# A change to a kernel

A Trainium2 kernel in raw Bass. Each change is traced through the code before it is run; then its result is given, and at the end why.

## The inputs

From the reference program:

~~~python
kernel_name = 'mk_flamingo_gated_d1_seqx_r4_573a83'
~~~

The reference program's inputs, by name, type and shape:

~~~text
x: float32 [16, 128, 256]
ctx_1024: float32 [16, 128, 256]
g_xattn: float32 [1]
g_ffn: float32 [1]
L0_xattn_Wq: float32 [256, 256]
L0_xattn_bq: float32 [256]
L0_xattn_Wk: float32 [256, 256]
L0_xattn_bk: float32 [256]
L0_xattn_Wv: float32 [256, 256]
L0_xattn_bv: float32 [256]
L0_xattn_Wo: float32 [256, 256]
L0_xattn_bo: float32 [256]
L0_ffn_Wg: float32 [256, 16]
L0_ffn_W1: float32 [16, 256, 512]
L0_ffn_b1: float32 [16, 512]
L0_ffn_W11: float32 [16, 256, 512]
L0_ffn_b11: float32 [16, 512]
L0_ffn_W2: float32 [16, 512, 256]
L0_ffn_b2: float32 [16, 256]
L0_ffn_Ws1: float32 [256, 1024]
L0_ffn_bs1: float32 [1024]
L0_ffn_Ws11: float32 [256, 1024]
L0_ffn_bs11: float32 [1024]
L0_ffn_Ws2: float32 [1024, 256]
L0_ffn_bs2: float32 [256]
~~~

## The kernel

This version passes the check below. Parts that the changes do not touch are left out, as marked.

~~~python
from contextlib import ExitStack
import concourse.bass as bass
from concourse import mybir
P = 128
F32 = mybir.dt.float32
F32R = mybir.dt.float32r
I32 = mybir.dt.int32
U32 = mybir.dt.uint32
ALU = mybir.AluOpType
ACT = mybir.ActivationFunctionType
AX = mybir.AxisListType
TILES = 16
D = 256
DC = D // P
CTX = 128
NH = 16
DH = D // NH
HG = P // DH
RT = 2
RH = HG // RT
CW = 2 * DH
E = 16
HID = 512
HC = HID // P
SHID = 1024
SC = SHID // P
HALVES = SHID // HID
EPS = 1e-5
SCALE = DH ** -0.5
PAIRS = TILES // 2
UNITS = 4
TOKENS = TILES * P
TOPK = 2
BLOCKS = (TOPK * TOKENS + E * (P - 1)) // P
ROWS = BLOCKS * P
# ... lines 36 to 41 stand in the diff
UCOLS = 2 * DC * HID
DCOLS = HC * D
BCOLS = 2 * HID + D
ZROWS = WSLOTS * DCOLS // D
ZDMAS = -(-BLOCKS // ZROWS)
GROUP = 4
PIECES = 2 * (PAIRS - 4)
GATHERS = 8
NEXT_PIECES = 4
PAD = TILES // 2
EARLY = 2 * (PAIRS - 1)
WARM = 10
ROUNDED = 3
WR = 3 * DC * D
C_ID, C_TRI, C_ONE, C_HM = 0, P, 2 * P, 3 * P
C_IE = C_HM + HG
C_IB = C_IE + E
C_IT = C_IB + BLOCKS
CONSTS = C_IT + TILES
B_Q, B_K, B_V, B_S1, B_S11 = 0, DC, 2 * DC, 3 * DC, 3 * DC + SC
BIASES = 3 * DC + 2 * SC
def flamingo_layer(nc, x, ctx_t, attn_w, col_bias, bo, g_xattn, g_ffn, w_gate, up_w, down_w, expert_bias,
                   bs2, consts, out):
    es = ExitStack()
    with es:
        def sb(name, shape, dt=F32):
            return es.enter_context(nc.sbuf_tensor(name, shape, dt))
        def sem(name):
            return es.enter_context(nc.semaphore(name))
        sorted_x = nc.dram_tensor("sorted_x", (ROWS, D), F32, kind="Internal").ap()
        sorted_y = nc.dram_tensor("sorted_y", (ROWS, D), F32, kind="Internal").ap()
        big = es.enter_context(nc.psum_tensor("big", [P, 2, 2, 512], F32))
        mid = es.enter_context(nc.psum_tensor("mid", [P, 2, 512], F32))
        work = es.enter_context(nc.psum_tensor("work", [P, 512], F32))
        last = es.enter_context(nc.psum_tensor("last", [P, 512], F32))
        const = sb("const", [P, CONSTS])
        ident = const[:, C_ID:C_ID + P]
# ... lines 79 to 88 left out
        dring = sb("dring", [P, WSLOTS, DCOLS])
        with nc.sbuf_tensor("bring", [P, WSLOTS, BCOLS], F32) as whole:
            bring = whole
        ctx_r = sb("ctx_r", [P, 2, 2, DC * 2 * CTX], F32R)
        sb("bring_rest", [P, WSLOTS * BCOLS - 4 * DC * 2 * CTX])
# ... lines 94 to 109 left out
        blk_f = sb("blk_f", [P, BLOCKS])
        blk_item = sb("blk_item", [P, BLOCKS], I32)
# ... lines 112 to 134 left out
        gshT = part(2 * HC * 512).rearrange("p (s c n) -> p s c n", s=2, c=HC)
        sil = part(2 * 512).rearrange("p (s n) -> p s n", s=2)
        rt = part(4 * TILES * E).rearrange("p (i n) -> p i n", i=4)
        blk_cmp = part(BLOCKS * E).rearrange("p (b e) -> p b e", e=E)
        taken[0] -= (4 * TILES + BLOCKS) * E
        blocks_at = taken[0]
        hb1 = part(2 * HID).rearrange("p (s n) -> p s n", s=2)
        hb11 = part(2 * HID).rearrange("p (s n) -> p s n", s=2)
        gg = part(2 * HID).rearrange("p (s n) -> p s n", s=2)
        gT = part(2 * HID).rearrange("p (s c n) -> p s c n", s=2, c=HC)
        xs = part(XBUFS * D).rearrange("p (s n) -> p s n", s=XBUFS)
        ysb = part(2 * D).rearrange("p (s n) -> p s n", s=2)
# ... lines 147 to 154 left out
        last_bank = (last, work, mid[:, 0, :], mid[:, 1, :])
        first_bank = (work, last, mid[:, 0, :], mid[:, 1, :])
        raw_first = dring[:, 1:WSLOTS, :].rearrange("p s n -> p (s n)")
# ... lines 158 to 195 left out
        xsT_ready = sem("xsT_ready")
# ... lines 197 to 247 left out
        scores_ready = sem("scores_ready")
        negmax_ready = sem("negmax_ready")
        exps_done = sem("exps_done")
        rinv_ready = sem("rinv_ready")
        probs_ready = sem("probs_ready")
        upper_ready = sem("upper_ready")
        pt_ready = sem("pt_ready")
        pt_copied = sem("pt_copied")
        av_ready = sem("av_ready")
        heads_copied = sem("heads_copied")
        o_ps = sem("o_ps")
        o_taken = sem("o_taken")
        xf_ready = sem("xf_ready")
        xf_kept = sem("xf_kept")
        lg_ps = sem("lg_ps")
        lg_taken = sem("lg_taken")
        choice_ready = sem("choice_ready")
        choice_kept = sem("choice_kept")
        onehots_ready = sem("onehots_ready")
        rank_ps = sem("rank_ps")
        totals_ps = sem("totals_ps")
        rank_taken = sem("rank_taken")
        table_ready = sem("table_ready")
        pos_ready = sem("pos_ready")
        gate_exp_in = sem("gate_exp_in")
        gate_exp = sem("gate_exp")
        scattered = sem("scattered")
        w_even = sem("w_even")
        w_odd = sem("w_odd")
        xs0_loaded = sem("xs0_loaded")
        xs1_loaded = sem("xs1_loaded")
        xs2_loaded = sem("xs2_loaded")
# ... lines 280 to 285 stand in the diff
        s_ready = sem("s_ready")
        g_ready = sem("g_ready")
        gt_ps = sem("gt_ps")
        down_ps = sem("down_ps")
        y_ready = sem("y_ready")
        y_st_even = sem("y_st_even")
        y_st_odd = sem("y_st_odd")
        sh_ps = sem("sh_ps")
        silu_ready = sem("silu_ready")
        gsh_ready = sem("gsh_ready")
        z_ps = sem("z_ps")
        z_taken = sem("z_taken")
        bs2_added = sem("bs2_added")
        bs2_ready = sem("bs2_ready")
        gathered_0 = sem("gathered_0")
        gathered_4 = sem("gathered_4")
        gathered_8 = sem("gathered_8")
        gathered_12 = sem("gathered_12")
        gathered = (gathered_0, gathered_4, gathered_8, gathered_12)
        combined = sem("combined")
        gates_ready = sem("gates_ready")
        stored = sem("stored")
        def chunk_used(engine, n):
            h, c = divmod(n, HC)
            if c == HC - 1:
                engine.wait_ge(z_ps, TILES + GROUP * (h + 1))
            else:
                engine.wait_ge(gs_used, (HC - 1) * h + c + 1)
        block = es.enter_context(nc.Block())
        LAST = PAIRS - 1
        @block.sync
        def _(sp):
# ... lines 318 to 332 left out
            def load_down(i):
                done = w_odd if i % 2 else w_even
                sp.dma_start(dring[:, i % WSLOTS, :], down_w[i]).then_inc(done, 16)
                if 0 < i <= E:
                    sp.dma_start(bring[:, i % WSLOTS, :], expert_bias[i - 1].partition_broadcast(P)).then_inc(done, 16)
            sp.wait_ge(exps_done, 1)
            sp.wait_ge(xs_zero, 1)
            for r in range(0, BLOCKS, ZROWS):
                n = min(ZROWS, BLOCKS - r)
                sp.dma_start(sorted_x[r * P:(r + n) * P, :].rearrange("(p t) n -> p t n", p=P),
                             dring[:, :, :].rearrange("p s (t n) -> p (s t) n", n=D)[:, 0:n, :]).then_inc(zeroed, 16)
# ... lines 344 to 352 left out
            with sp.Fori(0, LAST - 1) as j:
# ... lines 354 to 367 left out
            for b in range(XBUFS):
                sp.dma_start(xs[:, b, :], sorted_x[b * P:(b + 1) * P, :]).then_inc(xs_loaded[b], 16)
            sp.wait_ge(table_ready, 1)
            for i in range(3, ITEMS):
# ... lines 372 to 376 left out
                else:
                    end = sp.value_load(blk_end[0:1, bass.ds(i - WSLOTS - 1, 1)], min_val=1, max_val=BLOCKS)
                    sp.wait_ge(y_ready, end)
# ... lines 380 to 385 left out
        def _(pe):
            mm, tr = nc.tensor.matmul, nc.tensor.transpose
            def project_xnT(j, bank=work):
                pe.wait_ge(xn_ready, 2 * j + 2)
                for b in range(2):
                    for c in range(DC):
                        i = tr(bank[:, (2 * c + b) * P:(2 * c + b + 1) * P], xn[:, b, c * P:(c + 1) * P], ident)
                i.then_inc(xnT_ps, 1)
            def project(w, src, done, bank):
                for m in range(DC):
                    for c in range(DC):
                        i = mm(bank[:, m * 2 * P:(m + 1) * 2 * P], wqkvo[:, w, c, m * P:(m + 1) * P], src[:, c, :],
# ... lines 398 to 401 left out
            def project_rounded(w, hi, lo, done):
                for m in range(DC):
                    for c in range(DC):
                        bank = work[:, m * 2 * P:(m + 1) * 2 * P]
                        w_hi, w_lo = wr_hi[:, w, c, m * P:(m + 1) * P], wr_lo[:, w, c, m * P:(m + 1) * P]
                        mm(bank, w_hi, hi[:, c, :], start=(c == 0), stop=False)
                        mm(bank, w_hi, lo[:, c, :], start=False, stop=False)
                        i = mm(bank, w_lo, hi[:, c, :], start=False, stop=(c == DC - 1))
                i.then_inc(done, 1)
            def project_k(j, slot=0):
# ... lines 412 to 414 left out
                else:
                    pe.wait_ge(ctx_loaded, 16 * j + 16)
                    project(1, ctxT_1 if j == 1 else ctxT, k_ps, work)
            def project_q(j, bank=work):
# ... lines 419 to 423 left out
            def project_v(j, bank=work, halves=range(2), slot=0):
                src = ctxT_1 if isinstance(j, int) and j == 1 else ctxT
                for b in halves:
                    for c in range(DC):
                        o, rows = bank[:, b * D:(b + 1) * D], slice(b * CTX, (b + 1) * CTX)
                        if rounded(j):
                            mm(o, ctx_hi[slot][:, c, rows], wr_hi[:, 2, c, :], start=(c == 0), stop=False)
                            mm(o, ctx_hi[slot][:, c, rows], wr_lo[:, 2, c, :], start=False, stop=False)
                            i = mm(o, ctx_lo[slot][:, c, rows], wr_hi[:, 2, c, :], start=False, stop=(c == DC - 1))
                        else:
                            i = mm(o, src[:, c, rows], wqkvo[:, 2, c, :], start=(c == 0), stop=(c == DC - 1))
                if 1 in halves:
                    i.then_inc(v_ps, 1)
            def scores(j, u):
# ... lines 438 to 444 left out
                for r in range(RT):
                    strip = slice(r * P // RT, (r + 1) * P // RT)
                    i = mm(big[:, u % 2, r, :], qT[strip, m, b * P:(b + 1) * P],
                           kblk[strip, u % 2, :, :].rearrange("p h k -> p (h k)"), start=True, stop=True)
                i.then_inc(scores_ready, 1)
            def transpose_probs(j, u):
# ... lines 451 to 454 left out
                for g in range(2):
                    if not (isinstance(n, int) and n < 1):
                        pe.wait_ge(pt_copied, 2 * n - 1 + g)
                    for h in range(4):
                        i = tr(mid[:, g, h * P:(h + 1) * P], probs[:, u % 2, 4 * g + h, :], ident)
                    i.then_inc(pt_ready, 1)
            def weigh_values(j, u, slot):
# ... lines 462 to 466 left out
                for half in range(2):
                    for s in range(P // CW):
                        h = 2 * s + half
                        i = mm(last[s * CW:(s + 1) * CW, 0:P], vpad[:, slot, u, h, :], pT[:, h // 4, h % 4, :],
                               start=(half == 0), stop=(half == 1))
                i.then_inc(av_ready, 1)
            def project_out(j, b, bank=work):
                pe.wait_ge(heads_copied, 4 * j + 2 * b + 2)
                for m in range(DC):
                    i = mm(bank[:, 0:D], outT[:, 2 * b + m, :], wqkvo[:, 3, m, :], start=(m == 0), stop=(m == DC - 1))
                i.then_inc(o_ps, 1)
            def transpose_xf(j):
                pe.wait_ge(xf_ready, 2 * j + 2)
                for b in range(2):
                    for c in range(DC):
                        i = tr(work[:, (2 * c + b) * P:(2 * c + b + 1) * P], xfs[:, b, c * P:(c + 1) * P], ident)
                i.then_inc(xfT_ps, 1)
            def router(j):
                pe.wait_ge(xfT_ready, j + 1)
                for b in range(2):
                    for c in range(DC):
                        i = mm(work[:, b * P:(b + 1) * P], xfT[:, c, b * P:(b + 1) * P], wg_pad[:, c, :],
                               start=(c == 0), stop=(c == DC - 1))
                i.then_inc(lg_ps, 1)
            def pair(j, slot, ahead, ahead2, behind):
                for u in range(UNITS):
# ... lines 493 to 500 left out
                    elif ahead:
                        scores(j + 1, u - 2)
                    if behind and u == 1:
                        pe.wait_ge(kT_ready, DC * j + 2 * DC) if ahead else pe.wait_ge(o_taken, 2 * j - 1)
# ... lines 505 to 508 left out
                    if ahead and behind and u == 2:
# ... lines 510 to 515 left out
                    if ahead and u == 0:
                        pe.wait_ge(o_taken, 2 * j - 1) if behind else pe.wait_ge(xnT_ready, j + 2)
                        project_k(j + 1, 1 - slot)
                    if ahead and u == 1:
                        pe.wait_ge(o_taken, 2 * j) if behind else pe.wait_ge(kT_ready, DC * j + 2 * DC)
                        project_q(j + 1)
                    if behind and u == 2:
                        pe.wait_ge(v_copied, j + 2) if ahead else pe.wait_ge(o_taken, 2 * j)
# ... lines 524 to 530 left out
            for n in range(WARM):
                mm(work[:, 0:PAD * E], zeros, zeros, start=True, stop=True)
            pe.wait_ge(ident_loaded, 16)
            project_xnT(0, mid[:, 0, :])
# ... lines 535 to 539 left out
            project_v(0, mid[:, 1, :], [0])
            scores(0, 0)
            scores(0, 1)
            project_v(0, mid[:, 1, :], [1])
# ... lines 544 to 552 left out
            with pe.Fori(1, LAST // 2) as i:
# ... lines 554 to 557 left out
            def shared_up(s, c, halves=range(2)):
                h, g = divmod(s, TILES // GROUP)
                n = HC * s + c
# ... lines 561 to 565 left out
                for w in halves:
                    for k in range(DC):
                        o = (w * DC + k) * HID + c * P
                        w_hi, w_lo = u_hi[:, slot, o:o + P], u_lo[:, slot, o:o + P]
                        mm(big[:, c % 2, w, :], w_hi, x_hi[k], start=(k == 0), stop=False)
                        mm(big[:, c % 2, w, :], w_hi, x_lo[k], start=False, stop=False)
                        i = mm(big[:, c % 2, w, :], w_lo, x_hi[k], start=False, stop=(k == DC - 1))
                if 1 in halves:
                    i.then_inc(sh_ps, 1)
            def shared_ups(s):
                for c in range(HC):
                    shared_up(s, c)
            def shared_down(s, tiles=range(GROUP)):
                slot = (ITEMS - 1) % WSLOTS if s >= TILES // GROUP else 0
                for t in tiles:
# ... lines 581 to 583 left out
                    for c in range(HC):
                        if t == 0:
                            pe.wait_ge(gsh_ready, HC * s + c + 1)
                        i = mm(first_bank[t][:, 0:D], gshT[:, s % 2, c, t * P:(t + 1) * P], dring[:, slot, c * D:(c + 1) * D],
                               start=(c == 0), stop=(c == HC - 1))
# ... lines 589 to 591 left out
            project_out(LAST, 1, last)
            pe.wait_ge(split_done, 1)
            pe.wait_ge(xfT_kept, 2)
            shared_up(0, 0)
            shared_up(0, 1, [0])
            pe.wait_ge(o_taken, 2 * LAST + 2)
            transpose_xf(LAST)
            shared_up(0, 1, [1])
            router(LAST)
            shared_up(0, 2)
            pe.wait_ge(onehots_ready, 1)
            mm(mid[:, 1, 0:E], const[:, C_ONE:C_ONE + P], run[:, 0, PAD + TILES - 1, :], start=True, stop=True).then_inc(totals_ps, 1)
            mm(mid[:, 0, 0:E], const[:, C_TRI:C_TRI + P], run[:, 0, PAD + TILES - 1, :], start=True, stop=True).then_inc(rank_ps, 1)
            shared_up(0, 3)
            pe.wait_ge(xfT_kept, 4)
            shared_up(1, 0)
            shared_up(1, 1)
            shared_up(1, 2)
            shared_up(1, 3)
            pe.wait_ge(w_even, 32)
            pe.wait_ge(rank_taken, 1)
            shared_down(0)
            pe.wait_ge(xfT_kept, PAIRS)
            shared_ups(2)
            shared_down(1)
            shared_ups(3)
            shared_down(2)
            def item_of(b):
                return pe.value_load(blk_item[0:1, bass.ds(b, 1)], min_val=1, max_val=E)
            def transpose_rows(b, q, bank=work):
                pe.wait_ge(xs_loaded[q], 4 * (b - q) + 16)
                if not (isinstance(b, int) and b <= 1):
                    pe.wait_ge(xsT_ready, b)
# ... lines 625 to 630 stand in the diff
                pe.wait_ge(split_done, pe.snap(item + 1))
                pe.wait_ge(w_even, pe.snap(32 * (item // 2) + 32))
                pe.wait_ge(w_odd, pe.snap(32 * ((item + 1) // 2)))
                pe.wait_ge(xsT_ready, b + 1)
                if not (isinstance(b, int) and b < 2):
                    pe.wait_ge(h_taken, b - 1)
                for w in range(2):
                    for k in range(DC):
                        o = (w * DC + k) * HID
                        x_hi, x_lo = xsT_hi[:, p, k * P:(k + 1) * P], xsT_lo[:, p, k * P:(k + 1) * P]
# ... lines 641 to 647 stand in the diff
                    pe.wait_ge(gT_ready, b)
                for c in range(HC):
                    i = tr(mid[:, 0, c * P:(c + 1) * P], gg[:, p, c * P:(c + 1) * P], ident)
                i.then_inc(gt_ps, 1)
# ... lines 652 to 689 stand in the diff
            transpose_hidden(BLOCKS - 1, (BLOCKS - 1) % 2)
            down(BLOCKS - 2, BLOCKS % 2)
            shared_up(4, 1)
            down(BLOCKS - 1, (BLOCKS - 1) % 2)
            def last_down(n):
                h, c = divmod(n, HC)
                pe.wait_ge(gs_lo_ready, n + 1)
                if n == 0:
                    pe.wait_ge(d_split, 1)
                    pe.wait_ge(g_ready, BLOCKS)
                    pe.wait_ge(xsT_ready, BLOCKS)
                    pe.wait_ge(gT_ready, BLOCKS)
                    pe.wait_ge(y_ready, BLOCKS)
                for t in range(GROUP):
                    if c == 0 and h > 0:
                        pe.wait_ge(z_taken, TILES + GROUP * (h - 1) + t + 1)
                    g_hi, g_lo = gs_hi[:, n % 2, t * P:(t + 1) * P], gs_lo[:, n % 2, t * P:(t + 1) * P]
                    w_hi, w_lo = d_hi[:, c * D:(c + 1) * D], d_lo[:, c * D:(c + 1) * D]
                    mm(last_bank[t][:, 0:D], g_hi, w_hi, start=(c == 0), stop=False)
                    mm(last_bank[t][:, 0:D], g_hi, w_lo, start=False, stop=False)
                    i = mm(last_bank[t][:, 0:D], g_lo, w_hi, start=False, stop=(c == HC - 1))
                    if c == HC - 1:
                        i.then_inc(z_ps, 1)
                    elif t == GROUP - 1:
                        i.then_inc(gs_used, 1)
            for n in range(2, 4 * HC):
                shared_up(4 + n // HC, n % HC)
                last_down(n - 2)
            last_down(4 * HC - 2)
            last_down(4 * HC - 1)
        @block.scalar
        def _(act):
            act.dma_start(x_all[:, 1, :], x[:, 1, :]).then_inc(x_second_loaded, 16)
# ... lines 723 to 736 left out
            def copy_probs(j, u):
# ... lines 738 to 740 left out
                for g in range(1 if isinstance(j, int) and j == LAST and u > 0 else 2):
                    act.wait_ge(pt_ready, 2 * n + g + 1)
                    nc.scalar.activation(pT[:, g, :, :].rearrange("p h q -> p (h q)"), mid[:, g, :], ACT.Copy) \
# ... lines 744 to 774 left out
            def pair(j, slot, ahead, ahead2, behind, behind2):
                for u in range(UNITS):
# ... lines 777 to 784 left out
                    elif ahead:
# ... lines 786 to 800 left out
            with act.Fori(1, LAST // 2) as i:
# ... lines 802 to 805 left out
            act.wait_ge(raw_odd, 16)
            for n in range(NEXT_PIECES):
                part = slice(n * UCOLS // NEXT_PIECES, (n + 1) * UCOLS // NEXT_PIECES)
                nc.scalar.activation(u_hi[:, 1, part], raw_first[:, part], ACT.Copy).then_inc(next_hi, 1)
            def shared_silu(s, c):
                n = HC * s + c
                o = B_S1 + HC * (s // (TILES // GROUP)) + c
                act.wait_ge(sh_ps, n + 1)
                if n >= 2:
                    act.wait_ge(gsh_ready, n - 1)
                nc.scalar.activation(sil[:, c % 2, :], big[:, c % 2, 0, :], ACT.Silu, bias=bias[:, o:o + 1]) \
                    .then_inc(silu_ready, 1)
            for s in range(4):
                for c in range(HC):
                    shared_silu(s, c)
            act.wait_ge(gate_exp_in, 1)
            nc.scalar.activation(gtmp[:, 1, :], gtmp[:, 0, :], ACT.Exp).then_inc(gate_exp, 1)
            def silu(b, p):
                act.wait_ge(h1_ready, b + 1)
                if isinstance(b, int) and b < 1:
                    act.wait_ge(z_taken, 4 * GROUP)
                else:
                    act.wait_ge(g_ready, b)
                nc.scalar.activation(last[:, :], hb1[:, p, :], ACT.Silu).then_inc(s_ready, 1)
            def copy_hidden(b, p):
                act.wait_ge(gt_ps, b + 1)
                if not (isinstance(b, int) and b < 2):
                    act.wait_ge(down_ps, b - 1)
                nc.scalar.activation(gT[:, p, :, :].rearrange("p c n -> p (c n)"), mid[:, 0, :], ACT.Copy).then_inc(gT_ready, 1)
            def load_rows(b, q):
                act.wait_ge(xs_ps, b - XBUFS + 1)
                act.dma_start(xs[:, q, :], sorted_x[bass.ds(b * P, P), :]).then_inc(xs_loaded[q], 16)
# ... lines 838 to 865 stand in the diff
                if n >= 2:
                    chunk_used(act, n - 2)
                nc.scalar.activation(gs_hi[:, n % 2, :], gshT[:, h % 2, c, :], ACT.Copy).then_inc(gs_hi_ready, 1)
            for n in range(4 * HC):
                shared_silu(4 + n // HC, n % HC)
                if n < 2:
                    store_rows(BLOCKS - 2 + n, (BLOCKS + n) % 2)
                round_hidden(n)
            for t in range(TILES - 2, TILES):
                act.wait_ge(combined, t + 1)
                act.wait_ge(z_taken, TILES + t + 1)
                act.dma_start(out[:, t, :], x_all[:, t, :]).then_inc(stored, 16)
            act.wait_ge(stored, 16 * TILES)
        @block.vector
        def _(dve):
            v = nc.vector
            links = [0, 0]
            base = [0]
            def link(ins):
                links[0] += 1
                ins.then_inc(dve_step, 1)
                dve.wait_ge(dve_step, base[0] + links[0])
            def carry(n=0):
                v.memset(carrier[:, n:n + 1], 0.0)
            def norm_var(src, mv, ve, nm, b, done):
                carry()
                link(v.bn_stats(stats[:, b, :], src))
                carry()
                link(v.bn_aggr(mv[:, b, :], stats[:, b, :]))
                if nm is not None:
                    v.tensor_scalar(nm[:, b:b + 1], mv[:, b, 0:1], -1.0, None, ALU.mult)
                v.tensor_scalar(ve[:, b:b + 1], mv[:, b, 1:2], EPS, None, ALU.add).then_inc(done, 1)
# ... lines 898 to 907 left out
            def add_attention(j, b, bank=work):
# ... lines 909 to 911 left out
                v.scalar_tensor_tensor(out=x_all[:, n, :], in0=bank[:, 0:D], scalar=tanh_g[:, 0:1], in1=x_all[:, n, :],
                                       op0=ALU.mult, op1=ALU.add).then_inc(o_taken, 1)
# ... lines 914 to 941 left out
            def copy_upper(j, u):
# ... lines 943 to 945 left out
                v.tensor_copy(pT[:, 1, :, :].rearrange("p h q -> p (h q)"), mid[:, 1, :]).then_inc(pt_copied, 1)
            def copy_xnT(j, bank=work):
# ... lines 948 to 963 left out
            def copy_k(j):
# ... lines 965 to 967 left out
                for m in range(DC):
                    v.tensor_scalar(kT[:, m, :], work[:, m * 2 * P:(m + 1) * 2 * P], bias[:, B_K + m:B_K + m + 1], None, ALU.add) \
                        .then_inc(kT_ready, 1)
            def copy_q(j, bank=work):
# ... lines 972 to 974 left out
                for m in range(DC):
                    v.tensor_scalar(qT[:, m, :], bank[:, m * 2 * P:(m + 1) * 2 * P], bias[:, B_Q + m:B_Q + m + 1], SCALE,
                                    ALU.add, ALU.mult).then_inc(qT_ready, 1)
            def copy_v(j, slot, bank=work):
# ... lines 979 to 983 left out
            def copy_xfT(j):
# ... lines 985 to 988 left out
                v.tensor_copy(xfT[:, :, :].rearrange("p c n -> p (c n)"), work[:, :]).then_inc(xfT_ready, 1)
            def choose_copy(j):
                dve.wait_ge(lg_ps, j + 1)
                v.tensor_copy(logits[:, :, :], work[:, 0:2 * P].rearrange("p (b e) -> p b e", b=2)[:, :, 0:E]) \
# ... lines 993 to 1009 left out
            def marks(first, end):
# ... lines 1011 to 1013 left out
                link(v.tensor_tensor(oh[:, PAD + first:PAD + end, :], chosen[:, 0, first:end, :], chosen[:, 1, first:end, :], ALU.add))
            def count_early():
                src, cur, step = oh, 1, 1
                while step < EARLY:
                    link(v.tensor_tensor(run[:, cur, PAD:PAD + EARLY, :], src[:, PAD:PAD + EARLY, :],
                                         src[:, PAD - step:PAD + EARLY - step, :], ALU.add))
                    src, cur, step = run[:, cur], 1 - cur, 2 * step
                assert cur == 1
            def count_last():
                marks(EARLY, TILES)
                for t in range(EARLY, TILES):
                    ins = v.tensor_tensor(run[:, 0, PAD + t, :], run[:, 0, PAD + t - 1, :], oh[:, PAD + t, :], ALU.add)
# ... lines 1026 to 1054 left out
            def pair(j, slot, ahead, behind, ahead2):
                for u in range(UNITS):
# ... lines 1057 to 1066 left out
                    elif ahead:
# ... lines 1068 to 1070 left out
                    elif ahead:
# ... lines 1072 to 1079 left out
                    if ahead and u < 2:
# ... lines 1081 to 1085 left out
                    if ahead and behind and u == 2:
# ... lines 1087 to 1106 left out
            copy_xnT(0, mid[:, 0, :])
# ... lines 1108 to 1116 left out
            copy_v(0, 0, mid[:, 1, :])
# ... lines 1118 to 1127 left out
            with dve.Fori(1, LAST // 2) as i:
# ... lines 1129 to 1135 left out
            def copy_rows(b, p, bank=work):
                dve.wait_ge(xs_ps, b + 1)
                if not (isinstance(b, int) and b < 2):
                    dve.wait_ge(up_ps, b - 1)
                v.tensor_copy(xsT_hi[:, p, :], bank[:, 0:D]).then_inc(rows_hi, 1)
                dve.wait_ge(rows_hi, b + 1)
                v.tensor_tensor(xsT_lo[:, p, :], bank[:, 0:D], xsT_hi[:, p, :], ALU.subtract).then_inc(xsT_ready, 1)
            def shared_hidden(s, chunks):
                for c in chunks:
                    n = HC * s + c
                    o = B_S11 + HC * (s // (TILES // GROUP)) + c
# ... lines 1147 to 1149 left out
                    v.scalar_tensor_tensor(out=gshT[:, s % 2, c, :], in0=big[:, c % 2, 1, :], scalar=bias[:, o:o + 1],
                                           in1=sil[:, c % 2, :], op0=ALU.add, op1=ALU.mult).then_inc(gsh_ready, 1)
            def add_shared(s, tiles=range(GROUP)):
                h, g = divmod(s, TILES // GROUP)
                for t in tiles:
# ... lines 1155 to 1160 left out
                    v.scalar_tensor_tensor(out=x_all[:, tile, :], in0=bank[:, 0:D], scalar=tanh_g[:, 1:2],
                                           in1=x_all[:, tile, :], op0=ALU.mult, op1=ALU.add).then_inc(z_taken, 1)
                    dve.wait_ge(z_taken, n + 1)
            for b in range(2):
                add_attention(LAST, b, last if b else work)
# ... lines 1166 to 1186 left out
            link(v.tensor_scalar(cnt[:, 0, :], mid[:, 1, 0:E], P / 2 - 0.5, 1.0 / P, ALU.add, ALU.mult))
            link(v.tensor_scalar(cnt[:, 1, :], cnt[:, 0, :], ROUND, None, ALU.add))
            link(v.tensor_scalar(pre[:, 0, AT:], cnt[:, 1, :], -ROUND, 1.0, ALU.add, ALU.max))
            cur, step = 0, 1
            while step < E:
                link(v.tensor_tensor(pre[:, 1 - cur, AT:], pre[:, cur, AT:], pre[:, cur, AT - step:AT + E - step], ALU.add))
# ... lines 1193 to 1195 left out
            v.scalar_tensor_tensor(out=cnt[:, 0, :], in0=starts, scalar=float(P), in1=mid[:, 0, 0:E], op0=ALU.mult, op1=ALU.add) \
                .then_inc(rank_taken, 1)
            dve.wait_ge(rank_taken, 1)
            link(v.tensor_tensor(r3(0), run[:, 0, PAD - 1:PAD + TILES - 1, :], cnt[:, 0, :].unsqueeze(1).to_broadcast([P, TILES, E]), ALU.add))
            prod = rt[:, 1:1 + TOPK, :].rearrange("p k (t e) -> p k t e", t=TILES)
            link(v.tensor_tensor(prod, chosen[:, :, :, :], r3(0).unsqueeze(1).to_broadcast([P, TOPK, TILES, E]), ALU.mult))
            link(v.tensor_reduce(pos_f[:, :, :].rearrange("p k t -> p (k t)"), prod.rearrange("p k t e -> p (k t) e"), AX.X, ALU.add))
            v.tensor_copy(pos[:, :, :], pos_f[:, :, :]).then_inc(pos_ready, 1)
            shared_hidden(0, [3])
            shared_hidden(1, [0])
            v.tensor_copy(blk_end[:, :], ends)
            link(v.tensor_tensor(blk_cmp[:, :, :], ends.unsqueeze(1).to_broadcast([P, BLOCKS, E]),
                                 const[:, C_IB:C_IB + BLOCKS].unsqueeze(2).to_broadcast([P, BLOCKS, E]), ALU.is_le))
            link(v.tensor_reduce(blk_f[:, :], blk_cmp[:, :, :], AX.X, ALU.add))
            v.tensor_scalar(blk_item[:, :], blk_f[:, :], float(E - 1), 1.0, ALU.min, ALU.add).then_inc(table_ready, 1)
            def next_lo(n):
                part = slice(n * UCOLS // NEXT_PIECES, (n + 1) * UCOLS // NEXT_PIECES)
                dve.wait_ge(next_hi, n + 1)
                return v.tensor_tensor(u_lo[:, 1, part], raw_first[:, part], u_hi[:, 1, part], ALU.subtract)
            next_lo(0)
            for n in range(1, NEXT_PIECES):
                shared_hidden(1, [n])
                ins = next_lo(n)
            ins.then_inc(split_done, 1)
            dve.wait_ge(w_even, 32)
            add_shared(0)
            shared_hidden(2, range(HC))
            add_shared(1)
            shared_hidden(3, range(HC))
            add_shared(2)
            add_shared(3, range(2))
            copy_rows(0, 0, big[:, 0, 0, :])
            copy_rows(1, 1, big[:, 0, 1, :])
            add_shared(3, range(2, GROUP))
            dve.wait_ge(gate_exp, 1)
            link(v.tensor_scalar(gtmp[:, 2, :], gtmp[:, 1, :], 1.0, None, ALU.add))
            link(v.reciprocal(gtmp[:, 0, :], gtmp[:, 2, :]))
            link(v.tensor_scalar(gate[:, 0, :], gtmp[:, 0, :], tanh_g[:, 1:2], None, ALU.mult))
            v.tensor_tensor(gate[:, 1, :], gate[:, 0, :], gtmp[:, 1, :], ALU.mult).then_inc(gates_ready, 1)
            def slot_of(b):
                item = dve.value_load(blk_item[0:1, bass.ds(b, 1)], min_val=1, max_val=E)
# ... lines 1237 to 1247 stand in the diff
                dve.wait_ge(h_taken, b + 1)
                if not (isinstance(b, int) and b < 2):
                    dve.wait_ge(gt_ps, b - 1)
                v.tensor_tensor(gg[:, p, :], last[:, :], hb11[:, p, :], ALU.mult).then_inc(g_ready, 1)
            def add_out_bias(b, p):
                slot = slot_of(b)
# ... lines 1254 to 1283 stand in the diff
                v.tensor_tensor(gs_lo[:, n % 2, :], gshT[:, h % 2, c, :], gs_hi[:, n % 2, :], ALU.subtract).then_inc(gs_lo_ready, 1)
            shared_hidden(4, [0])
            add_out_bias(BLOCKS - 1, (BLOCKS - 1) % 2)
            keep_rest(0)
            shared_hidden(4, [1])
            def combine(t):
                n, yg = t % GATHERS, yg_b if t >= GATHERS else yg_a
                dve.wait_ge(gathered[t // GROUP], 32 * GROUP)
                link(v.scalar_tensor_tensor(out=x_all[:, t, :], in0=yg[:, n, 0, :], scalar=gate[:, 0, t:t + 1], in1=x_all[:, t, :],
                                            op0=ALU.mult, op1=ALU.add))
                v.scalar_tensor_tensor(out=x_all[:, t, :], in0=yg[:, n, 1, :], scalar=gate[:, 1, t:t + 1], in1=x_all[:, t, :],
                                       op0=ALU.mult, op1=ALU.add).then_inc(combined, 1)
            dve.wait_ge(gates_ready, 1)
            dve.wait_ge(bs2_added, TILES // GROUP)
            keep_rest(1)
            tiles_at = {6: (0, 1), 7: (2, 3), 9: (4, 5), 11: (6, 7), 12: (8, 9, 10), 13: (11,), 14: (12, 13), 15: (15,)}
            for n in range(2, 4 * HC):
                h, c = divmod(n, HC)
                if n == 13:
                    add_shared(3 + h)
                shared_hidden(4 + h, [c])
                if n == 9:
                    keep_rest(n)
                    add_shared(3 + h)
                if n == 4 * HC - 1:
                    keep_rest(n)
                for t in tiles_at.get(n, ()):
                    combine(t)
                if n != 9 and n != 4 * HC - 1:
                    keep_rest(n)
                if n == 4 * HC - 2:
                    combine(TILES - 2)
                if h > 0 and c == 1 and n not in (9, 13):
# ... lines 1317 to 1319 left out
        def _(pool):
# ... lines 1321 to 1356 left out
            def bias_x(j):
                pool.wait_ge(xn_ready, 2 * j + 2)
                rows = x_all[:, bass.ds(2 * j, 2), :]
                g.tensor_tensor(rows, rows, bo_g.unsqueeze(1).to_broadcast([P, 2, D]), ALU.add).then_inc(x_biased, 1)
# ... lines 1361 to 1391 left out
            def pair(j, ahead, behind, ahead2, behind2, split_first=False):
# ... lines 1393 to 1395 left out
                for u in range(UNITS):
# ... lines 1397 to 1400 left out
                    elif ahead:
# ... lines 1402 to 1404 left out
                    elif ahead:
# ... lines 1406 to 1428 left out
            g.memset(dring[:, :, :], 0.0).then_inc(xs_zero, 1)
# ... lines 1430 to 1433 left out
            g.tensor_tensor(head_mask[:, :], const[:, C_HM:C_HM + RH], const[:, C_HM + RH:C_HM + HG], ALU.add).then_inc(mask_ready, 1)
# ... lines 1435 to 1446 left out
            with pool.Fori(2, LAST - 2) as j:
# ... lines 1448 to 1466 left out
            pool.wait_ge(sh_ps, HC * TILES // GROUP)
# ... lines 1468 to 1470 left out
            def split_expert(i, slot):
                pool.wait_ge(raw_odd if slot else raw_even, 8 * i + (8 if slot else 0))
                end = pool.value_load(blk_end[0:1, bass.ds(i - USLOTS - 1, 1)], min_val=1, max_val=BLOCKS)
                pool.wait_ge(up_ps, end)
                g.tensor_tensor(pool_mark[:, :], mhalf[:, :], mhalf[:, :], ALU.mult)
                split(PIECES + i - 2, raw[:, slot, :], slot, 0, 1)
            with pool.Fori(0, (E - 2) // 2) as i:
# ... lines 1478 to 1484 left out
            for t in range(0, TILES, GROUP):
                rows = x_all[:, t:t + GROUP, :]
                g.tensor_tensor(rows, rows, bs2_bc[:, :].unsqueeze(1).to_broadcast([P, GROUP, D]), ALU.add).then_inc(bs2_added, 1)
            pool.wait_ge(up_ps, BLOCKS)
            pool.wait_ge(w_odd, 32 * (ITEMS // 2 - 1) + 16)
            g.tensor_copy(d_hi, dring[:, (ITEMS - 1) % WSLOTS, :]).then_inc(d_hi_done, 1)
            pool.wait_ge(d_hi_done, 1)
            g.tensor_tensor(d_lo, dring[:, (ITEMS - 1) % WSLOTS, :], d_hi, ALU.subtract).then_inc(d_split, 1)
            pool.wait_ge(y_st_even, 16 * ((BLOCKS + 1) // 2))
            pool.wait_ge(y_st_odd, 16 * (BLOCKS // 2))
# ... lines 1495 to 1502 left out
def kernel(x, ctx_1024, g_xattn, g_ffn, L0_xattn_Wq, L0_xattn_bq, L0_xattn_Wk, L0_xattn_bk, L0_xattn_Wv, L0_xattn_bv,
# ... lines 1504 to 1508 left out
    def rows(w):
# ... lines 1510 to 1513 left out
    attn_w = np.stack([rows(np.asarray(w).T) for w in (L0_xattn_Wq, L0_xattn_Wk, L0_xattn_Wv, L0_xattn_Wo)], axis=1)
# ... lines 1515 to 1519 left out
    halves = [slice(h * HID, (h + 1) * HID) for h in range(HALVES)]
    half_up = [np.concatenate([rows(np.asarray(w)[:, h]).reshape(P, -1) for w in (L0_ffn_Ws1, L0_ffn_Ws11)], axis=1) for h in halves]
    half_down = [rows(np.asarray(L0_ffn_Ws2)[h]).reshape(P, -1) for h in halves]
# ... lines 1523 to 1532 left out
    consts[:, C_IB:C_IB + BLOCKS] = np.arange(BLOCKS)
    consts[:, C_IT:C_IT + TILES] = np.arange(TILES) * P
    ins = {
# ... lines 1536 to 1538 left out
        "g_xattn": np.asarray(g_xattn), "g_ffn": np.asarray(g_ffn), "w_gate": rows(L0_ffn_Wg),
# ... lines 1540 to 1551 left out
~~~

## The check

Each version is built for the chip and then run in the instruction-level simulator with its race detector on. The run must end, and the outputs must be finite and agree with the reference within bounds. A version can fail by a data race, a semaphore race, a deadlock, NaN or inf, wrong values, a read of memory that it has not written, or a refusal by the build. The simulator fills memory that was never written with NaN and refuses most reads of bytes that still belong to an earlier tile.

## Change 1, to the kernel above

~~~diff
--- before.py
+++ after.py
@@ -36,6 +36,7 @@
 XBUFS = 4
 AHEAD = 6
 LOOPED = (BLOCKS - 1 - AHEAD) // 4 * 4
+TWOS = LOOPED // 4
 ITEMS = E + 2
 USLOTS = 2
 WSLOTS = 3
@@ -280,6 +281,7 @@
         xs3_loaded = sem("xs3_loaded")
         xs_loaded = (xs0_loaded, xs1_loaded, xs2_loaded, xs3_loaded)
         xs_ps = sem("xs_ps")
+        up_first_ps = sem("up_first_ps")
         up_ps = sem("up_ps")
         h1_ready = sem("h1_ready")
         h_taken = sem("h_taken")
@@ -625,6 +627,15 @@
                 for c in range(DC):
                     i = tr(bank[:, c * P:(c + 1) * P], xs[:, q, c * P:(c + 1) * P], ident)
                 i.then_inc(xs_ps, 1)
+            def transpose_two_rows(b, q):
+                pe.wait_ge(xs_loaded[q], 4 * (b - q) + 16)
+                pe.wait_ge(xs_loaded[q + 1], 4 * (b - q) + 16)
+                pe.wait_ge(xsT_ready, b)
+                for r in range(2):
+                    for c in range(DC):
+                        o = (r * DC + c) * P
+                        i = tr(work[:, o:o + P], xs[:, q + r, c * P:(c + 1) * P], ident)
+                i.then_inc(xs_ps, 2)
             def up(b, p):
                 item = item_of(b)
                 slot = pe.snap(item % USLOTS)
@@ -641,7 +652,7 @@
                         mm(big[:, p, w, :], x_hi, u_hi[:, slot, o:o + HID], start=(k == 0), stop=False)
                         mm(big[:, p, w, :], x_hi, u_lo[:, slot, o:o + HID], start=False, stop=False)
                         i = mm(big[:, p, w, :], x_lo, u_hi[:, slot, o:o + HID], start=False, stop=(k == DC - 1))
-                i.then_inc(up_ps, 1)
+                    i.then_inc(up_ps if w else up_first_ps, 1)
             def transpose_hidden(b, p):
                 pe.wait_ge(g_ready, b + 1)
                 if not (isinstance(b, int) and b < 1):
@@ -652,38 +663,46 @@
             def down(b, p):
                 slot = pe.snap(item_of(b) % WSLOTS)
                 pe.wait_ge(gT_ready, b + 1)
-                if not (isinstance(b, int) and b < 1):
-                    pe.wait_ge(y_ready, b)
+                if not (isinstance(b, int) and b < 2):
+                    pe.wait_ge(y_ready, b - 1)
                 for c in range(HC):
-                    i = mm(mid[:, 1, 0:D], gT[:, p, c, :], dring[:, slot, c * D:(c + 1) * D], start=(c == 0), stop=(c == HC - 1))
+                    i = mm(mid[:, 1, p * D:(p + 1) * D], gT[:, p, c, :], dring[:, slot, c * D:(c + 1) * D], start=(c == 0), stop=(c == HC - 1))
                 i.then_inc(down_ps, 1)
             pe.wait_ge(table_ready, 1)
-            def slot(n, q, rows, ahead):
-                p = q % 2
-                if ahead:
-                    up(n + 1, 1 - p)
-                if rows:
-                    transpose_rows(n + 3, (q + 3) % XBUFS)
-                transpose_hidden(n, p)
-                down(n - 1, 1 - p)
+            def two(n, q):
+                up(n, 0)
+                up(n + 1, 1)
+                transpose_two_rows(n + 2, (q + 2) % XBUFS)
+                transpose_hidden(n, 0)
+                down(n - 1, 1)
+                transpose_hidden(n + 1, 1)
+                down(n, 0)
             shared_down(3, range(2))
             transpose_rows(0, 0, big[:, 0, 0, :])
             transpose_rows(1, 1, big[:, 0, 1, :])
             shared_down(3, range(2, GROUP))
             pe.wait_ge(xsT_ready, 2)
             up(0, 0)
+            up(1, 1)
             pe.wait_ge(z_taken, 4 * GROUP)
-            transpose_rows(2, 2)
-            up(1, 1)
-            transpose_rows(3, 3)
+            transpose_two_rows(2, 2)
             transpose_hidden(0, 0)
-            for n in range(1, 5):
-                slot(n, n % XBUFS, True, True)
-            with pe.Fori(1, LOOPED // 4) as i:
-                for q in range(1, 5):
-                    slot(4 * i + q, q % XBUFS, True, True)
-            for n in range(LOOPED + 1, BLOCKS - 1):
-                slot(n, n % XBUFS, n + 3 < BLOCKS, True)
+            transpose_hidden(1, 1)
+            down(0, 0)
+            two(2, 2)
+            with pe.Fori(1, TWOS) as i:
+                two(4 * i, 0)
+                two(4 * i + 2, 2)
+            for n in range(LOOPED, BLOCKS - 3, 2):
+                two(n, n % XBUFS)
+            up(BLOCKS - 3, 0)
+            up(BLOCKS - 2, 1)
+            transpose_rows(BLOCKS - 1, (BLOCKS - 1) % XBUFS)
+            transpose_hidden(BLOCKS - 3, 0)
+            down(BLOCKS - 4, 1)
+            up(BLOCKS - 1, 0)
+            transpose_hidden(BLOCKS - 2, 1)
+            down(BLOCKS - 3, 0)
             pe.wait_ge(h_taken, BLOCKS)
             pe.wait_ge(split_done, ITEMS)
             shared_up(4, 0)
@@ -838,28 +857,29 @@
             def store_rows(b, p):
                 act.wait_ge(y_ready, b + 1)
                 act.dma_start(sorted_y[bass.ds(b * P, P), :], ysb[:, p, :]).then_inc(y_st_odd if p else y_st_even, 16)
-            def slot(n, q, rows, store, ahead):
-                if rows:
-                    load_rows(n + AHEAD, (q + AHEAD) % XBUFS)
-                if ahead:
-                    silu(n + 1, 1 - q % 2)
-                copy_hidden(n, q % 2)
-                if store:
-                    store_rows(n - 2, q % 2)
+            def two(n, q, loads, stores):
+                for r in stores:
+                    store_rows(n - 3 + r, 1 - r)
+                for r in loads:
+                    load_rows(n + XBUFS + r, q + r)
+                silu(n, 0)
+                silu(n + 1, 1)
+                copy_hidden(n, 0)
+                if not (isinstance(n, int) and n == BLOCKS - 3):
+                    copy_hidden(n + 1, 1)
             act.wait_ge(scattered, 16 * TILES * TOPK)
-            load_rows(4, 0)
-            load_rows(5, 1)
-            silu(0, 0)
-            load_rows(6, 2)
-            silu(1, 1)
-            copy_hidden(0, 0)
-            for n in range(1, 5):
-                slot(n, n % XBUFS, True, n > 1, True)
-            with act.Fori(1, LOOPED // 4) as i:
-                for q in range(1, 5):
-                    slot(4 * i + q, q % XBUFS, True, True, True)
-            for n in range(LOOPED + 1, BLOCKS):
-                slot(n, n % XBUFS, n + AHEAD < BLOCKS, True, n + 1 < BLOCKS)
+            two(0, 0, (0, 1), ())
+            two(2, 2, (0, 1), (1,))
+            with act.Fori(1, TWOS) as i:
+                two(4 * i, 0, (0, 1), (0, 1))
+                two(4 * i + 2, 2, (0, 1), (0, 1))
+            for n in range(LOOPED, BLOCKS - 1, 2):
+                two(n, n % XBUFS, [r for r in (0, 1) if n + XBUFS + r < BLOCKS], (0, 1))
+            silu(BLOCKS - 1, 0)
+            copy_hidden(BLOCKS - 2, 1)
+            store_rows(BLOCKS - 4, 1)
+            copy_hidden(BLOCKS - 1, 0)
+            store_rows(BLOCKS - 3, 0)
             def round_hidden(n):
                 h, c = divmod(n, HC)
                 act.wait_ge(gsh_ready, TILES + n + 1)
@@ -1237,11 +1257,12 @@
                 return dve.snap(item % WSLOTS)
             def add_biases(b, p):
                 slot = slot_of(b)
-                dve.wait_ge(up_ps, b + 1)
+                dve.wait_ge(up_first_ps, b + 1)
                 if not (isinstance(b, int) and b < 2):
                     dve.wait_ge(s_ready, b - 1)
                     dve.wait_ge(g_ready, b - 1)
                 v.tensor_tensor(hb1[:, p, :], big[:, p, 0, :], bring[:, slot, 0:HID], ALU.add).then_inc(h1_ready, 1)
+                dve.wait_ge(up_ps, b + 1)
                 v.tensor_tensor(hb11[:, p, :], big[:, p, 1, :], bring[:, slot, HID:2 * HID], ALU.add).then_inc(h_taken, 1)
             def hidden(b, p):
                 dve.wait_ge(s_ready, b + 1)
@@ -1254,30 +1275,29 @@
                 dve.wait_ge(down_ps, b + 1)
                 if not (isinstance(b, int) and b < 2):
                     dve.wait_ge(y_st_odd if p else y_st_even, 8 * (b - p))
-                v.tensor_tensor(ysb[:, p, :], mid[:, 1, 0:D], bring[:, slot, 2 * HID:BCOLS], ALU.add).then_inc(y_ready, 1)
+                v.tensor_tensor(ysb[:, p, :], mid[:, 1, p * D:(p + 1) * D], bring[:, slot, 2 * HID:BCOLS], ALU.add).then_inc(y_ready, 1)
             dve.wait_ge(table_ready, 1)
-            def slot(n, q, rows, ahead):
-                p = q % 2
-                if ahead:
-                    add_biases(n + 1, 1 - p)
-                if rows:
-                    copy_rows(n + 3, 1 - p)
-                if ahead:
-                    hidden(n + 1, 1 - p)
-                add_out_bias(n - 1, 1 - p)
-            add_biases(0, 0)
-            copy_rows(2, 0)
-            hidden(0, 0)
-            add_biases(1, 1)
-            copy_rows(3, 1)
-            hidden(1, 1)
-            for n in range(1, 5):
-                slot(n, n % XBUFS, True, True)
-            with dve.Fori(1, LOOPED // 4) as i:
-                for q in range(1, 5):
-                    slot(4 * i + q, q % XBUFS, True, True)
-            for n in range(LOOPED + 1, BLOCKS):
-                slot(n, n % XBUFS, n + 3 < BLOCKS, n + 1 < BLOCKS)
+            def two(n, rows, outs):
+                add_biases(n, 0)
+                hidden(n, 0)
+                add_biases(n + 1, 1)
+                hidden(n + 1, 1)
+                for r in rows:
+                    copy_rows(n + 2 + r, r, work[:, r * D:(r + 1) * D])
+                for r in outs:
+                    add_out_bias(n - 1 + r, 1 - r)
+            two(0, (0, 1), (1,))
+            two(2, (0, 1), (0, 1))
+            with dve.Fori(1, TWOS) as i:
+                two(4 * i, (0, 1), (0, 1))
+                two(4 * i + 2, (0, 1), (0, 1))
+            for n in range(LOOPED, BLOCKS - 3, 2):
+                two(n, (0, 1), (0, 1))
+            two(BLOCKS - 3, (0,), (0,))
+            add_biases(BLOCKS - 1, 0)
+            hidden(BLOCKS - 1, 0)
+            add_out_bias(BLOCKS - 3, 0)
+            add_out_bias(BLOCKS - 2, 1)
             def keep_rest(n):
                 h, c = divmod(n, HC)
                 dve.wait_ge(gs_hi_ready, n + 1)
~~~

### Trace

1. The diff, hunk by hunk.
   - Constant TWOS.
   - New semaphore `up_first_ps`.
   - PE `transpose_two_rows` fills all 512 columns of bank `work` and adds 2 to `xs_ps`.
   - PE `up` increments `up_first_ps` after w=0 and `up_ps` after w=1.
   - PE `down` writes `mid[:, 1, p*D:(p+1)*D]` and waits `y_ready` b-1 instead of b.
   - The PE schedule goes in pairs of blocks.
   - ACT `two` reorders `sorted_y` stores, `xs` loads, `silu` (bank `last`) and `copy_hidden` (bank `mid[:,0]`).
   - DVE `add_biases` waits `up_first_ps`, then `up_ps`.
   - DVE `add_out_bias` reads the matching half of `mid[:,1]`.
   - DVE `two` reads `work` halves.

2. Loop coverage. BLOCKS = (4096 + 2032)//128 = 47, LOOPED = 40//4*4 = 40, TWOS = 10. The old `Fori(1, LOOPED // 4)` ran between static blocks 1..4 and 41, so its end is exclusive. The new form has static 0 and 2, then i=1..9 covering 4..39, then 40 and 42, then the tail 44, 45, 46. DVE runs `two(44, (0,), (0,))` and then 46; ACT runs 40, 42, 44 and then 46. Each block has one up, one TH (`transpose_hidden`) and one down; down(45) and down(46) are in the unchanged code after `shared_up(4, 0)`. Coverage is complete.

3. Row buffers. For b=2, q=2 the PE waits `xs_loaded[2]` and `[3]` at 16; for b=44, q=0 both waits are 192, the 12th load of each. Block 46 uses q=2 and waits 4*44+16=192, also the 12th. ACT loads n+4 and n+5 into q and q+1 after `xs_ps` n+1 and n+2. Could a load overwrite rows being transposed? The +2 sits on the last transpose, and matmuls complete in order, so both slots have been read. The Trainium skill speaks of compute increments of 1. An increment of 2 has no refusal in the printed lines, so it stays a small risk.

4. The `work` bank. `transpose_two_rows(b)` waits `xsT_ready` b, so both earlier reads are finished. DVE reads start only after the +2, so PE is not writing `work` meanwhile. The first use is preceded by `z_taken` 16. Row halves match: o = r*256, read at r*D. `copy_rows(n+3)` waits `up_ps` n+2, which frees the xsT buffer of parity 1.

5. `up(1, 1)` now precedes `z_taken`. Is `big[:,1]` free? Its last use is shared step (3,3). `shared_down(3)` waits `gsh_ready` 16 at t=0, which follows the DVE read and, through it, the ACT silu read. `xsT_ready` 2 covers the transposed rows in `big[:,0]`. Closed.

6. `up_first_ps`. The w=0 group is in bank `big[:,p,0]` and w=1 in `big[:,p,1]`. DVE reading the first while PE writes the second touches different 2 KiB banks. The next `up(b+2)` waits `h_taken` b+1. The waits for the buffers hb1 and hb11 (`s_ready`, `g_ready` at b-1) remain.

7. Weight ring. At up(n+1), item k needs the load gated by the end of item k-3. Each item has at least one block, so that end is at most n-1 as a count. `add_out_bias(n-2)` supplies `y_ready` n-1 at the end of the previous pair, so there is no cycle. Could the loads of i and i+2 mix on one semaphore? Load i+2 follows the last block b of item i-1, and down(b) always follows up(b+1), which waited for item i. The order holds.

8. Tail, run by hand. PE: up44, up45, rows46, TH44, down43, up46, TH45, down44, then TH46, down45, down46. ACT: stores 41 and 42, silu44, silu45, copy44, silu46, copy45, store43, copy46, store44. DVE: 44, 45, copy46, out43, 46, out44, out45. TH45 needs copy44; silu46 needs g 46 and up46; copy45 needs down43; out45 needs down45 and 22 odd stores (8*44=352), the last being store43. All are earlier in their queues, so no deadlock appears.

9. Start. ACT in `two(2)` first stores block 0, needing `y_ready` 1. DVE gives it after copy_rows(2) and (3), which need `transpose_two_rows(2, 2)` and then down(0). down(0) needs gT 1 from ACT copy 0, earlier than that store. It closes.

10. The output bank. Old `down` had `pe.wait_ge(y_ready, b)`: every DVE read of `mid[:,1,:]` ended before the next write. The new line is `pe.wait_ge(y_ready, b - 1)`, with columns p*256..p*256+255. Bytes are disjoint by parity: half 0 is bytes 0..1023, half 1 is 1024..2047. Both lie in one 2 KiB bank across all four quadrants. `start=True` in the other half clears only written-bits, and the earlier group is already finished, so its values survive.

11. Can the DVE read of one half overlap the PE write of the other? The PSUM page of the Trainium skill says a TensorE write and a VectorE read of one bank × quadrant collide even at disjoint columns. In `two(2)` PE issues down(1), TH3, down(2). DVE `add_out_bias(1, 1)` waits `down_ps` 2 and reads half 1. down(2) waits `gT_ready` 3 (ACT copy 2) and `y_ready` 1, meaning only out(0) is done. TH3 waits `g_ready` 4 and `gT_ready` 3.

12. Does any of those imply out(1) finished? DVE order is hidden(3), rows 4 and 5, out(1), out(2), so `g_ready` 4 comes before out(1). ACT copy 2 waits `gt_ps` 3 and `down_ps` 1, not out(1). Nothing orders out(1) with down(2).

13. The other pairing: down(1) against out(0). TH2 waits `g_ready` 3, and hidden(2) follows out(0) in DVE order; that one is ordered. In a middle pair, n=20: down(19) is ordered after out(18), but down(20) needs only `y_ready` 19 and is free against out(19). The unordered pair recurs in every trip. At the end, down(46) waits `y_ready` 45, so out(45) is free against it as well.

14. Weighing. Values, counts and queue order hold. The shared bank `mid[:,1]` lost its serialising wait, and from down(2) on a PE write and a DVE read of that bank are unordered. The forecast is a PSUM bank conflict reported by the race check, with a smaller chance that only byte overlap is examined.

Verdict before the run: it fails with a data race (chance of passing: 17 in 100).

### Result

The version failed with a data race.

~~~text
PsumBankConflict: PSUM bank conflict (core 0): DVE READ(mid) and the earlier PE WRITE(mid) both use PSUM bank 5, partitions 0-31, and nothing orders them: the earlier instruction is PE instruction #1276 and engine DVE is only synchronized with PE instructions through #1268.
Prior Instruction I-2260 :  PE Matmult out=[dt.float32@mid_set+512:[[1024, 128], [1, 256]]] in=[dt.float32@dring_set:R[PE_tmp_2258][[3072, 128], [1, 256]], dt.float32@arena_set+8576:[[16128, 128], [1, 128]]] start_tensor_calc=False stop_tensor_calc=True tile_size=(128, 128) tile_position=(0, 0)  update:S[down_ps]++1
Current Instruction I-6296 : DVE TensorTensor out=[dt.float32@arena_set+10496:[[16128, 128], [1, 256]]] in=[dt.float32@mid_set+768:[[1024, 128], [1, 256]], dt.float32@bring_set:R[DVE_tmp_6305][[3840, 128], [1, 256]]] op=AluOpType.add  update:S[y_ready]++1
~~~

## Trying a fix

Steps 10 to 12 found this: the DVE read at mid+768 is `add_out_bias(1, 1)`. PE #1268 ends `down(1)`; #1276, four transposes and four matmuls later, ends `down(2)` at mid+512, also bank 5. Wait `y_ready` b again; byte-disjoint halves may stay.

~~~diff
--- before.py
+++ after.py
@@ -664,6 +664,6 @@
                 slot = pe.snap(item_of(b) % WSLOTS)
                 pe.wait_ge(gT_ready, b + 1)
-                if not (isinstance(b, int) and b < 2):
-                    pe.wait_ge(y_ready, b - 1)
+                if not (isinstance(b, int) and b < 1):
+                    pe.wait_ge(y_ready, b)
                 for c in range(HC):
                     i = mm(mid[:, 1, p * D:(p + 1) * D], gT[:, p, c, :], dring[:, slot, c * D:(c + 1) * D], start=(c == 0), stop=(c == HC - 1))
~~~

Each `down(b)` now follows the read in out(b-1), including `down(46)` after out(45). The new risk is a cycle, but out(n-1) needs `down(n-1)`, issued earlier in the same pair, and a store of block n-3, which opens the ACT pair. In the tail, out(45) needs store 43, gated by `down(43)` and TH45. The counts close, leaving mainly a fault that the first one hid, such as around the `xs_ps` increment of 2. Chance of passing: 88 in 100.

The patched version passed the check.

The pass confirms that the restored wait orders out(b-1) before `down(b)` and that no cycle closes; it was not run on a chip. The patch cures the fault. It gives up the overlap of `down(n)` with out(n-1), so the column halves no longer buy a looser wait. In middle pairs, `add_out_bias(n - 1, 1)` placed before `hidden(n + 1, 1)` would also give order, through `g_ready`; the tail would need its own check, since the waits of `shared_up(4, 0)` and `shared_up(4, 1)` are left out. That placement was not run.

## Why change 1 failed

The rule, on the PSUM page of the Trainium skill, is per bank × quadrant, not per byte: a TensorE write and a VectorE read there must be ordered even at disjoint columns. Before the change, `pe.wait_ge(y_ready, b)` did this for `mid[:, 1]`. The page says such a meeting raises `PSUM_COLLISION`, with mostly wrong data read, so a chip would be harmed when the accesses overlap (not run).

The trace in hindsight. Steps 10 to 12 decided it and hold.

Step 13's claim about `down(46)` against out(45) passes over the left-out waits of `shared_up(4, 1)`, which stands between `down(45)` and `down(46)`; no run shows that instance. The patched version keeps `i.then_inc(xs_ps, 2)`, settling step 3's doubt for the build and simulator. It also keeps `up_first_ps`, the early `up(1, 1)` and the whole pair schedule with its tail, so its pass supports steps 5 to 9. Step 14's smaller chance, a check by bytes only, is refuted by the message.

To carry over. When a PSUM output is split into two column halves to loosen a wait, check whether both halves share a bank and quadrant. If they do, each engine's access to one half must still be ordered with any other engine's access to the other half, reads and writes alike.
